# A change to a kernel

A Trainium2 kernel in Tile. Each change is traced through the code before it is run; then its result is given, and at the end why.

## The inputs

From the reference program:

~~~python
kernel_name = 'mk_perceiver_d2_seqx_r4_6a7776'
~~~

The reference program's inputs, by name, type and shape:

~~~text
x: float32 [16, 64, 256]
ctx_1024: float32 [16, 1024, 256]
L0_xattn_Wq: float32 [256, 16, 64]
L0_xattn_bq: float32 [16, 64]
L0_xattn_Wk: float32 [256, 16, 64]
L0_xattn_bk: float32 [16, 64]
L0_xattn_Wv: float32 [256, 16, 64]
L0_xattn_bv: float32 [16, 64]
L0_xattn_Wo: float32 [16, 64, 256]
L0_xattn_bo: float32 [256]
L0_attn_wq: float32 [256, 64]
L0_attn_bq: float32 [64]
L0_attn_wqc: float32 [64, 128]
L0_attn_bqc: float32 [128]
L0_attn_wqr: float32 [256, 128]
L0_attn_bqr: float32 [128]
L0_attn_wkv: float32 [256, 64]
L0_attn_bkv: float32 [64]
L0_attn_wkr: float32 [256, 128]
L0_attn_bkr: float32 [128]
L0_attn_wkc: float32 [64, 128]
L0_attn_bkc: float32 [128]
L0_attn_wv: float32 [64, 256]
L0_attn_bv: float32 [256]
L0_attn_wo: float32 [256, 256]
L0_attn_bo: float32 [256]
L0_ffn_theta: float32 [256, 256]
L0_ffn_phi: float32 [256, 256]
L0_ffn_theta_noise: float32 [256, 256]
L0_ffn_phi_noise: float32 [256, 256]
L1_xattn_gamma_x: float32 [256]
L1_xattn_beta_x: float32 [256]
L1_xattn_gamma_l: float32 [256]
L1_xattn_beta_l: float32 [256]
L1_xattn_Wq: float32 [256, 512]
L1_xattn_Wkv: float32 [256, 1024]
L1_xattn_Wo: float32 [512, 256]
L1_attn_Wq: float32 [256, 1024]
L1_attn_Wk: float32 [256, 1024]
L1_attn_Wv: float32 [256, 1024]
L1_attn_Wpost: float32 [1024, 256]
L1_ffn_Wr: float32 [256, 8]
L1_ffn_W1: float32 [8, 256, 1024]
L1_ffn_W2: float32 [8, 1024, 256]
~~~

## The kernel

This version passes the check below. Parts that the changes do not touch are left out, as marked.

~~~python
from contextlib import ExitStack
import concourse.bass as bass
import concourse.tile as tile
from concourse import mybir
from concourse.masks import make_identity
from concourse._compat import with_exitstack
F32 = mybir.dt.float32
AF = mybir.ActivationFunctionType
ALU = mybir.AluOpType
AX = mybir.AxisListType
P = 128
B, M, D = 16, 64, 256
NTOK = B * M
NT = NTOK // P
NC = D // P
N = 1024
NKT = N // P
EPS = 1e-5
MASKED = -3.0e38
TWO_PI = 6.283185307179586
# ... lines 21 to 28 stand in the diff
NROWB = 2048
A_WQ, A_WKV, A_WQR, A_WQRS, A_WKR, A_WKRS = 0, 64, 128, 256, 384, 512
K2_COS, K2_SIN, K2_CAUSAL, K2_HEAD, K2_HALF = 0, 64, 128, 192, 200
NK2 = 456
K6_TRI, K6_IOTA, K6_COL, K6_DESC, K6_SEL = 0, 128, 256, 257, 265
NK6 = 1289
@with_exitstack
def kernel_body(
    ctx: ExitStack,
    tc: tile.TileContext,
    x: bass.AP,
    context: bass.AP,
    cols_in: bass.AP,
    rows_in: bass.AP,
# ... lines 43 to 49 stand in the diff
    x_wv: bass.AP,
    x_wo: bass.AP,
    a_w1: bass.AP,
    a_w2: bass.AP,
    a_wo: bass.AP,
    f_w: bass.AP,
    l_wq: bass.AP,
    l_wkv: bass.AP,
    l_wo: bass.AP,
    s_wq: bass.AP,
    s_wk: bass.AP,
    s_wv: bass.AP,
    s_wo: bass.AP,
    m_wr: bass.AP,
    m_w1: bass.AP,
    m_w2: bass.AP,
    out: bass.AP,
):
    nc = tc.nc
    glob = ctx.enter_context(tc.tile_pool(name="glob", bufs=1))
    small = ctx.enter_context(tc.tile_pool(name="small", bufs=4))
    ps = ctx.enter_context(tc.tile_pool(name="ps", bufs=3, space=bass.MemoryType.PSUM))
    xs = glob.tile([P, NT, D], F32, tag="xs", name="xs")
    ident = glob.tile([P, P], F32, tag="ident", name="ident")
# ... lines 74 to 79 stand in the diff
        if n % 2:
            nc.scalar.copy(dst, src)
        else:
            nc.vector.tensor_copy(dst, src)
    def load_weight(pool, w, name):
        t = pool.tile([P, w.shape[0] // P, w.shape[1]], F32, tag="w", name=name)
        nc.gpsimd.dma_start(out=t, in_=w.rearrange("(c p) n -> p c n", p=P))
        return t
    def inverse_std(dst, var):
        nc.scalar.activation(dst, var, AF.Sqrt, bias=eps, scale=1.0)
        nc.vector.reciprocal(dst, dst)
    def layer_norm(pool, src, dst, key, n=NT):
        st = pool.tile([P, n, 6], F32, tag="ln_st", name=f"st_{key}")
        mv = pool.tile([P, n, 2], F32, tag="ln_mv", name=f"mv_{key}")
        rstd = pool.tile([P, n], F32, tag="ln_rstd", name=f"rstd_{key}")
        for t in range(n):
            nc.vector.bn_stats(st[:, t, :], src[:, t, :])
            nc.vector.bn_aggr(mv[:, t, :], st[:, t, :])
        inverse_std(rstd, mv[:, :, 1])
        for t in range(n):
            nc.vector.tensor_scalar(
                dst[:, t, :], src[:, t, :], mv[:, t, 0:1], rstd[:, t : t + 1],
                ALU.subtract, ALU.mult,
            )
    def turn_tile(pool, xn, key, gain=None, shift=None):
        hT = pool.tile([P, NC, P], F32, tag="hT", name=f"hT_{key}")
        pt = bank([P, NC, P], f"lnT_{key}")
        for c in range(NC):
            nc.tensor.transpose(pt[:, c, :], xn[:, 0, c * P : (c + 1) * P], ident)
        if gain is None:
            nc.vector.tensor_copy(hT, pt)
        else:
            for c in range(NC):
                nc.scalar.activation(
                    hT[:, c, :], pt[:, c, :], AF.Identity,
                    bias=cols[:, shift + c : shift + c + 1],
                    scale=cols[:, gain + c : gain + c + 1],
                )
        return hT
    def project_tile(dst, w, w0, m, hT):
        for c in range(NC):
            nc.tensor.matmul(
                dst, lhsT=w[:, c, w0 : w0 + m], rhs=hT[:, c, :],
                start=(c == 0), stop=(c == NC - 1),
            )
    def soft_exp(pool, s, n, key):
        nmax = small.tile([P, 1], F32, tag="nmax", name=f"nmax_{key}")
        nc.vector.tensor_reduce(nmax, s, AX.X, ALU.max, negate=True)
        pr = pool.tile([P, n], F32, tag="pr", name=f"pr_{key}")
        total = small.tile([P, 1], F32, tag="total", name=f"total_{key}")
        nc.scalar.activation(pr, s, AF.Exp, bias=nmax, scale=1.0, accum_out=total)
        return pr, total
    def soft_norm(pr, total, key):
# ... lines 133 to 156 stand in the diff
    make_identity(nc, ident)
    nc.gpsimd.memset(eps, EPS)
    wq1 = load_weight(wpool, x_wq, "wq1")
    ctx_tiles = {0: load_ctx(0)}
    wkT1 = load_weight(wpool, x_wk, "wkT1")
    nc.sync.dma_start(out=xs[:, 1:, :], in_=x3[:, 1:, :])
    rows = side.tile([P, NROW], F32, tag="rows", name="rows")
    k2 = side.tile([P, NK2], F32, tag="k2", name="k2")
# ... lines 165 to 171 left out
    def norm_x(t):
        xn_x[t] = x_h.tile([P, 1, D], F32, tag="xn_x", name=f"xn_x_{t}")
        layer_norm(x_h, xs[:, t : t + 1, :], xn_x[t], f"x_{t}", 1)
    norm_x(0)
    hT_x[0] = turn_tile(x_h, xn_x.pop(0), "x_0")
    with tc.tile_pool(name="x_start", bufs=1) as sp:
        rowsb = sp.tile([P, NROWB], F32, tag="rowsb", name="rowsb")
        nc.gpsimd.dma_start(out=rowsb, in_=rowsb_in.broadcast_to([P, NROWB]))
        wv1 = load_weight(wpool, x_wv, "wv1")
        ctx_tiles[1] = load_ctx(1)
        wo1 = load_weight(wpool, x_wo, "wo1")
        nc.gpsimd.dma_start(out=rows, in_=rows_in.broadcast_to([P, NROW]))
# ... lines 184 to 191 left out
        nc.gpsimd.tensor_tensor(
            prod, wq1, bk_row.unsqueeze(1).broadcast_to([P, NC, 1024]), ALU.mult
        )
        nc.vector.tensor_reduce(wqb, prod.rearrange("p c (h e) -> p c h e", e=64), AX.X, ALU.add)
        prod2 = sp.tile([P, 1024], F32, tag="prod2", name="x_prod2")
        nc.gpsimd.tensor_tensor(prod2, rowsb[:, R_XBQ : R_XBQ + 1024], bk_row, ALU.mult)
        nc.vector.tensor_reduce(bqk, prod2.rearrange("p (h e) -> p h e", e=64), AX.X, ALU.add)
        nc.vector.tensor_scalar(wqb, wqb, 0.125, None, ALU.mult)
        nc.vector.tensor_scalar(bqk, bqk, 0.125, None, ALU.mult)
        turns = sp.tile([P, NC, 2, D], F32, tag="turns", name="f_turns")
        for k in range(2):
            nc.gpsimd.tensor_tensor(
                wcs[:, :, k, :], fw[:, :, 2 * k, :], fw[:, :, 2 * k + 1, :], ALU.add
# ... lines 205 to 210 left out
        for part in (6.28125, 1.9350051879882812e-03, 3.0199160617950838e-07):
# ... lines 212 to 224 left out
    def small_stages(t):
        v = {}
        def norm(key):
            v["xn"] = a_one.tile([P, 1, D], F32, tag="xn", name=f"xn_{key}_{t}")
            layer_norm(a_one, xs[:, t : t + 1, :], v["xn"], f"{key}_{t}", 1)
        def turn(key):
            v["hT"] = turn_tile(a_one, v["xn"], f"{key}_{t}")
        def project():
            hT = v["hT"]
# ... lines 234 to 247 left out
            qT = a_one.tile([P, 2, P], F32, tag="qT", name=f"a_qT_{t}")
            kT = a_one.tile([P, 2, P], F32, tag="kT", name=f"a_kT_{t}")
# ... lines 250 to 286 left out
            v["oT"] = a_one.tile([P, 2, P], F32, tag="oT", name=f"a_oT_{t}")
# ... lines 288 to 299 left out
            pr = a_two.tile([P, 8, 64], F32, tag="pr", name=f"a_pr_{t}_{g}")
# ... lines 301 to 319 left out
            v["pT", g] = a_one.tile([P, 4, P], F32, tag="pT", name=f"a_pT_{t}_{g}")
# ... lines 321 to 369 left out
    st = ExitStack()
    two = st.enter_context(tc.tile_pool(name="x_two", bufs=2))
    one = st.enter_context(tc.tile_pool(name="x_one", bufs=1))
    ps_s = st.enter_context(tc.tile_pool(name="x_ps_s", bufs=2, space=bass.MemoryType.PSUM))
    ps_o = st.enter_context(tc.tile_pool(name="x_ps_o", bufs=1, space=bass.MemoryType.PSUM))
    NPAIR = 8
    NSTEP = B * NPAIR
    PER_TILE = 2 * NPAIR
    ctxT, qT, qk, kb, pT, acc, pct, oT, probs = {}, {}, {}, {}, {}, {}, {}, {}, {}
    def queries(t, g):
        if g == 0:
            qT[t] = one.tile([P, NPAIR, P], F32, tag="qT", name=f"x_qT_{t}")
        pq = bank([P, 4, P], f"x_pq_{t}_{g}")
        for j in range(4):
            i = 4 * g + j
            for c in range(NC):
                nc.tensor.matmul(
                    pq[:, j, :], lhsT=wq1[:, c, i * P : (i + 1) * P],
                    rhs=hT_x[t][:, c, :],
                    start=(c == 0), stop=(c == NC - 1),
                )
        for j in range(4):
            i = 4 * g + j
            nc.vector.tensor_scalar(
                qT[t][:, i, :], pq[:, j, :], cols[:, C_XBQ + i : C_XBQ + i + 1], 0.125,
                ALU.add, ALU.mult,
            )
    def key_bias(t):
        kb[t] = two.tile([P, 2, NPAIR], F32, tag="kb", name=f"x_kb_{t}")
        pb = bank([P, NPAIR, 2], f"x_pb_{t}")
# ... lines 400 to 436 left out
        pt = bank([P, 4, P], f"ctxT_{b}_{g}")
# ... lines 438 to 444 left out
    def scores(s):
        b, i = divmod(s, NPAIR)
        t, u = divmod(b, 2)
        sc = ps_s.tile([P, N], F32, tag="s", name=f"x_s_{s}")
        for n in range(2):
            for c in range(NC):
                nc.tensor.matmul(
                    sc[:, n * 512 : (n + 1) * 512],
                    lhsT=qk[t][:, c, u, 2 * i : 2 * i + 2, :].rearrange("p h q -> p (h q)"),
                    rhs=ctxT[b][:, c, n * 512 : (n + 1) * 512],
                    start=(c == 0), stop=(c == NC - 1),
                )
        nmax = small.tile([P, 1], F32, tag="nmax", name=f"nmax_x_{s}")
        nc.vector.tensor_reduce(nmax, sc, AX.X, ALU.max, negate=True)
        add = kb[t][:, u, i : i + 1]
        shift = small.tile([P, 1], F32, tag="shift", name=f"shift_x_{s}")
        nc.vector.scalar_tensor_tensor(shift, nmax, add, add, ALU.subtract, ALU.add)
        pr = two.tile([P, N], F32, tag="pr", name=f"pr_x_{s}")
        total = small.tile([P, 1], F32, tag="total", name=f"total_x_{s}")
        nc.scalar.activation(pr, sc, AF.Exp, bias=shift, scale=1.0, accum_out=total)
        probs[s] = pr, total
    def turn_probs(s):
        pr, total = probs.pop(s)
        soft_norm(pr, total, f"x_{s}")
        w, j = divmod(s, 2)
        if j == 0:
            pT[w] = two.tile([P, NKT, 2, P], F32, tag="pT", name=f"x_pT_{w}")
        for h in range(2):
            pt = bank([P, 4, P], f"x_pt_{s}_{h}")
            for k in range(4):
                kk = 4 * h + k
                nc.tensor.transpose(pt[:, k, :], pr[:, kk * P : (kk + 1) * P], ident)
            copy(h, pT[w][:, 4 * h : 4 * h + 4, j, :], pt)
    def gather(w, c):
        b, j = divmod(w, NPAIR // 2)
        t, u = divmod(b, 2)
        if u == 0 and j == 0 and c == 0:
            pct[t] = one.tile([P, NC, 16, P], F32, tag="pct", name=f"x_pct_{t}")
        if c == 0:
            acc[w] = ps_o.tile([P, NC, 4, M], F32, tag="o", name=f"x_po_{w}")
        for k in range(NKT):
            nc.tensor.matmul(
                acc[w][:, c], lhsT=ctx_tiles[b][k // 4][:, k % 4, c * P : (c + 1) * P],
                rhs=pT[w][:, k], start=(k == 0), stop=(k == NKT - 1),
            )
        if c == NC - 1:
            nc.scalar.copy(
                pct[t][:, :, 4 * j : 4 * j + 4, u * M : (u + 1) * M], acc.pop(w)
            )
            del pT[w]
    def values(t, g):
        if g == 0:
            oT[t] = one.tile([P, NPAIR, P], F32, tag="oT", name=f"x_oT_{t}")
        pv = bank([P, 4, P], f"x_pv_{t}_{g}")
        for j in range(4):
            i = 4 * g + j
            for c in range(NC):
                for h in range(2):
                    e0 = i * P + 64 * h
                    nc.tensor.matmul(
                        pv[64 * h : 64 * h + 64, j, :], lhsT=wv1[:, c, e0 : e0 + 64],
                        rhs=pct[t][:, c, 2 * i + h, :],
                        start=(c == 0), stop=(c == NC - 1),
                    )
        bv = cols[:, C_XBV + 4 * g : C_XBV + 4 * g + 4]
        nc.vector.tensor_tensor(
            oT[t][:, 4 * g : 4 * g + 4, :], pv, bv.unsqueeze(2).broadcast_to([P, 4, P]), ALU.add
        )
    def output(t):
        po = bank([P, D], f"x_out_{t}")
        for i in range(NPAIR):
            nc.tensor.matmul(
                po, lhsT=oT[t][:, i, :], rhs=wo1[:, i, :],
                start=(i == 0), stop=(i == NPAIR - 1),
            )
        nc.vector.tensor_tensor(xs[:, t, :], po, xs[:, t, :], ALU.add)
        nc.gpsimd.tensor_tensor(
            xs[:, t, :], xs[:, t, :], rows[:, R_XBO : R_XBO + D], ALU.add
        )
    for g in range(2):
        queries(0, g)
    for g in range(4):
        turn_context(0, g)
    for g in range(4):
        absorb(0, g)
    key_bias(0)
    scores(0)
    pieces = []
    for s in range(NSTEP):
        b, i = divmod(s, NPAIR)
# ... lines 535 to 540 stand in the diff
        if s >= 2:
            gather((s - 2) // 2, s % 2)
        if b + 1 < B and i % 2 == 0:
            turn_context(b + 1, i // 2)
        if t and at in (2, 3):
            values(t - 1, at - 2)
        if t and at == 4:
            output(t - 1)
            pieces = small_stages(t - 1)
        elif pieces:
            pieces.pop(0)()
        if t + 1 < NT:
            if at == 5:
                norm_x(t + 1)
                hT_x[t + 1] = turn_tile(x_h, xn_x.pop(t + 1), f"x_{t + 1}")
            elif at in (7, 8):
                queries(t + 1, at - 7)
            elif at == 9:
                key_bias(t + 1)
            elif 10 <= at < 14:
                absorb(t + 1, at - 10)
    assert not pieces
    for c in range(NC):
        gather(NSTEP // 2 - 1, c)
    for g in range(2):
        values(NT - 1, g)
    output(NT - 1)
    pieces = small_stages(NT - 1)
    st.close()
    stx.close()
# ... lines 571 to 627 stand in the diff
            if hh >= NHALF:
                return
            if g == 0:
                cnT[hh] = two.tile([P, NC, 512], F32, tag="cnT", name=f"l_cnT_{hh}")
            pt = bank([P, NC, 2, P], f"l_pt_{qq}")
# ... lines 633 to 643 stand in the diff
                return
            b, n = divmod(hh, 2)
            at = slice(n * 512, (n + 1) * 512)
            for i in (2 * g, 2 * g + 1):
                kr2 = kT[b, i, n] = kp.tile([P, 512], F32, tag="kT", name=f"l_kT_{b}_{i}_{n}")
                pk = bank([P, 512], f"l_pk_{kk}_{i}")
                for c in range(NC):
                    nc.tensor.matmul(
                        pk, lhsT=wkv4[:, c, i * P : (i + 1) * P], rhs=cnT[hh][:, c, :],
# ... lines 653 to 659 stand in the diff
                    nc.sync.dma_start(
                        out=ks[32 * r : 32 * r + 32, :], in_=kr[32 * o : 32 * o + 32, :]
                    )
# ... lines 663 to 769 stand in the diff
                nc.tensor.matmul(
                    po, lhsT=oT[t][:, i, :], rhs=wo4[:, i, :],
                    start=(i == 0), stop=(i == NPAIR - 1),
                )
            nc.vector.tensor_tensor(xs[:, t, :], po, xs[:, t, :], ALU.add)
# ... lines 775 to 789 stand in the diff
            issue_one()
            keys(kk)
            if kk % 2 == 0:
# ... lines 793 to 805 stand in the diff
                gather((s - 2) // 2, s % 2)
            turn_context(s + 6)
            keys(s + 5)
            issue_one()
            if t and at == 2:
# ... lines 811 to 828 stand in the diff
    wo5 = load_weight(wpool, s_wo, "wo5")
    hT = stw.enter_context(tc.tile_pool(name="hT", bufs=1)).tile([P, NC, NTOK], F32, tag="hT", name="hT")
    def transpose_tokens(src, key):
        for n in range(2):
            for c in range(NC):
                pt = bank([P, 4, P], f"lnT_{key}_{n}_{c}")
                for k in range(4):
                    nc.tensor.transpose(
                        pt[:, k, :], src[:, 4 * n + k, c * P : (c + 1) * P], ident
                    )
                copy(c, hT[:, c, n * 512 : (n + 1) * 512], pt.rearrange("p k t -> p (k t)"))
    def project(dst, w, w0, m, rhs_n):
        for c in range(NC):
            nc.tensor.matmul(
                dst, lhsT=w[:, c, w0 : w0 + m], rhs=hT[:, c, rhs_n * 512 : (rhs_n + 1) * 512],
                start=(c == 0), stop=(c == NC - 1),
            )
    with ExitStack() as st:
        one = st.enter_context(tc.tile_pool(name="s_one", bufs=1))
        two = st.enter_context(tc.tile_pool(name="s_two", bufs=2))
        ps_s = st.enter_context(tc.tile_pool(name="s_ps_s", bufs=1, space=bass.MemoryType.PSUM))
        NPAIR = 8
        xn = one.tile([P, NT, D], F32, tag="xn", name="xn5")
        layer_norm(one, xs, xn, "s")
        transpose_tokens(xn, "s")
        qbd = one.tile([P, NPAIR, 8, P], F32, tag="qbd", name="s_qbd")
        nc.gpsimd.memset(qbd, 0.0)
        oT = one.tile([P, NPAIR, NTOK], F32, tag="oT", name="s_oT")
        scored = {}
        def projections(n):
            kT = one.tile([P, NPAIR, 512], F32, tag="kT", name=f"s_kT_{n}")
            v = one.tile([P, 4, 1024], F32, tag="v", name=f"s_v_{n}")
            for i in range(NPAIR):
                pq = bank([P, 512], f"s_pq_{n}_{i}")
                project(pq, wq5, i * P, P, n)
                for h in range(2):
                    r = slice(64 * h, 64 * h + 64)
                    copy(h, qbd[r, i, :, r], pq[r].rearrange("p (b q) -> p b q", q=M))
                pk = bank([P, 512], f"s_pk_{n}_{i}")
                project(pk, wk5, i * P, P, n)
                nc.vector.tensor_scalar(kT[:, i, :], pk, 0.125, None, ALU.mult)
            for k in range(4):
                t = 4 * n + k
                for j in range(2):
                    pv = bank([P, 512], f"s_pv_{n}_{k}_{j}")
                    for c in range(NC):
                        nc.tensor.matmul(
                            pv, lhsT=hT[:, c, t * P : (t + 1) * P],
# ... lines 877 to 881 left out
        def self_scores(t, kT):
            k = t % 4
            sc = ps_s.tile([P, 1536], F32, tag="s", name=f"s_s_{t}")
# ... lines 885 to 893 left out
            pr = two.tile([P, 16, M], F32, tag="pr", name=f"s_pr_{t}")
# ... lines 895 to 899 left out
        def self_attend(t, v):
            k = t % 4
            pr = scored.pop(t)
# ... lines 903 to 906 left out
            for g in range(2):
                pt = bank([P, 4, P], f"s_pt_{t}_{g}")
# ... lines 909 to 913 left out
                pT = two.tile([P, 4, P], F32, tag="pT", name=f"s_pT_{t}_{g}")
# ... lines 915 to 946 left out
    NE, FF = m_w1.shape[0], m_w1.shape[2]
# ... lines 948 to 952 left out
    with ExitStack() as st:
        one = st.enter_context(tc.tile_pool(name="m_one", bufs=1))
        two = st.enter_context(tc.tile_pool(name="m_two", bufs=2))
# ... lines 956 to 962 left out
        xn = one.tile([P, NT, D], F32, tag="xn", name="xn6")
# ... lines 964 to 991 left out
        pr = bank([P, NT, NE], "m_rank")
        nc.tensor.matmul(pr, lhsT=k6[:, K6_TRI : K6_TRI + P], rhs=flat, start=True, stop=True)
        pn = bank([P, NT, NE], "m_count")
        nc.tensor.matmul(pn, lhsT=ones, rhs=flat, start=True, stop=True)
        before = one.tile([P, NT, NE], F32, tag="before", name="m_before")
        slot = one.tile([P, NT, NE], F32, tag="slot", name="m_slot")
# ... lines 998 to 1030 left out
        for e in range(NE):
# ... lines 1032 to 1043 left out
            for n in range(2):
                pb = bank([P, 512], f"m_pb_{e}_{n}")
                nc.tensor.matmul(
                    pb, lhsT=k6[0:NE, K6_SEL + e * P : K6_SEL + (e + 1) * P],
# ... lines 1048 to 1073 left out
def _constants(np):
    f = np.float32
    def rope(length, dim):
        inv = f(1.0) / f(10000.0) ** (np.arange(0, dim, 2, dtype=f) / f(dim))
        freqs = np.arange(length, dtype=f)[:, None] * inv[None, :]
        emb = np.concatenate([freqs, freqs], axis=-1)
        sign = np.where(np.arange(dim) < dim // 2, f(-1.0), f(1.0))
        return np.cos(emb).astype(f), (np.sin(emb) * sign).astype(f)
    row, feat = np.arange(P), np.arange(D)
    k2 = np.zeros((P, NK2), f)
    cos, sin = rope(M, P)
    k2[:, K2_COS : K2_COS + 64] = cos.T
    k2[:, K2_SIN : K2_SIN + 64] = sin.T
    k2[:, K2_CAUSAL : K2_CAUSAL + 64] = np.where(
        np.arange(M)[None, :] <= row[:, None] % M, f(0.0), f(MASKED)
    )
    k2[:, K2_HEAD : K2_HEAD + 8] = row[:, None] // 16 == np.arange(8)[None, :]
    k2[:, K2_HALF : K2_HALF + D] = (feat[None, :] // 16) % 2 == row[:, None] // 64
    k4 = np.concatenate([np.concatenate([a.T, a.T], axis=0) for a in rope(N, 64)], axis=1)
    k6 = np.zeros((P, NK6), f)
# ... lines 1094 to 1096 left out
    k6[:, K6_DESC : K6_DESC + 8] = 8 - np.arange(8)
    for e in range(8):
        k6[e, K6_SEL + e * P : K6_SEL + (e + 1) * P] = 1.0
    return k2, np.ascontiguousarray(k4), k6
def _layout(np, a):
    def columns(v, n):
        v = np.reshape(v, (-1,))
        return v.reshape(n, -1).T
    def tall(v):
        c = np.zeros((P, 1), np.float32)
        c[: v.size, 0] = v
        return c
    def swapped(w):
        return np.concatenate([w[..., P // 2 :], w[..., : P // 2]], axis=-1)
    cols = np.concatenate(
        [
            columns(a["L0_xattn_bq"], 8),
            columns(a["L0_xattn_bv"], 8),
            tall(a["L0_attn_bq"]),
            tall(a["L0_attn_bkv"]),
            tall(a["L0_attn_bqc"]),
            tall(a["L0_attn_bkc"]),
            tall(a["L0_attn_bqr"]),
            tall(swapped(a["L0_attn_bqr"])),
            tall(a["L0_attn_bkr"]),
# ... lines 1122 to 1127 stand in the diff
    rows = np.concatenate(
        [
            a["L0_xattn_bo"],
            a["L0_attn_bv"],
            a["L0_attn_bo"],
        ]
    )[None, :]
# ... lines 1135 to 1143 stand in the diff
        ("x", a["x"].reshape(NTOK, D)),
        ("context", a["ctx_1024"]),
        ("cols", cols),
        ("rows", rows),
# ... lines 1148 to 1154 stand in the diff
        ("x_wv", a["L0_xattn_Wv"].reshape(D, -1)),
        ("x_wo", a["L0_xattn_Wo"].reshape(-1, D)),
        (
            "a_w1",
            np.concatenate(
                [a["L0_attn_wq"], a["L0_attn_wkv"], wqr, swapped(wqr), wkr, swapped(wkr)], axis=1
            ),
        ),
        ("a_w2", np.concatenate([a["L0_attn_wqc"], a["L0_attn_wkc"], a["L0_attn_wv"]], axis=1)),
        ("a_wo", a["L0_attn_wo"]),
        (
            "f_w",
            np.concatenate(
# ... lines 1168 to 1176 left out
        ("l_wq", a["L1_xattn_Wq"]),
        ("l_wkv", a["L1_xattn_Wkv"]),
        ("l_wo", a["L1_xattn_Wo"]),
# ... lines 1180 to 1187 left out
def kernel(**inputs):
# ... lines 1189 to 1195 left out
    for name, a in _layout(_np, {k: _np.asarray(v) for k, v in inputs.items()}):
        a = _np.ascontiguousarray(a)
        arrays[f"in_{name}_dram"] = a
        args.append(
# ... lines 1200 to 1208 left out
~~~

## The check

Each version is built for the chip and then run in the instruction-level simulator with its race detector on. The run must end, and the outputs must be finite and agree with the reference within bounds. A version can fail by a data race, a semaphore race, a deadlock, NaN or inf, wrong values, a read of memory that it has not written, or a refusal by the build. The simulator fills memory that was never written with NaN and refuses most reads of bytes that still belong to an earlier tile. Tile gives a tile its slot at its first write; tiles of one tag take their slots in the order in which the code first writes them, while other ready work may be reordered; a deadlock over slots is found when the kernel is built.

## Change 1, to the kernel above

~~~diff
--- before.py
+++ after.py
@@ -21,8 +21,8 @@
 ROUND = 12582912.0
 C_XBQ, C_XBV = 0, 8
 C_BQ, C_BKV, C_BQC, C_BKC, C_BQR, C_BQRS, C_BKR, C_BKRS = range(16, 24)
-C_GL, C_BL = 24, 26
-NCOL = 28
+C_GL, C_BL, C_GX, C_BX = 24, 26, 28, 30
+NCOL = 32
 R_XBO, R_BV, R_BO = 0, 256, 512
 NROW = 768
 R_XBK, R_XBQ = 0, 1024
@@ -43,7 +43,6 @@
     rowsb_in: bass.AP,
     k2_in: bass.AP,
     k4_in: bass.AP,
-    rows4_in: bass.AP,
     k6_in: bass.AP,
     x_wq: bass.AP,
     x_wk: bass.AP,
@@ -74,6 +73,7 @@
     cols = glob.tile([P, NCOL], F32, tag="cols", name="cols")
     eps = glob.tile([P, 1], F32, tag="eps", name="eps")
     cstat = glob.tile([P, B * NKT, 2], F32, tag="cstat", name="cstat")
+    cshift, crstd = cstat[:, :, 0], cstat[:, :, 1]
     def bank(shape, name):
         return ps.tile(shape, F32, tag="p", name=name)
     def copy(n, dst, src):
@@ -133,24 +133,25 @@
         inv = small.tile([P, 1], F32, tag="inv", name=f"inv_{key}")
         nc.vector.reciprocal(inv, total)
         nc.vector.tensor_scalar(pr, pr, inv, None, ALU.mult)
+    wpool = ctx.enter_context(tc.tile_pool(name="wbig", bufs=4))
+    stc = ExitStack()
+    cpool = stc.enter_context(tc.tile_pool(name="ctx", bufs=6))
     stx = ExitStack()
-    wpool = stx.enter_context(tc.tile_pool(name="wx", bufs=4))
-    cpool = stx.enter_context(tc.tile_pool(name="ctx", bufs=6))
     x_h = stx.enter_context(tc.tile_pool(name="x_h", bufs=2))
     early = ExitStack()
     side = early.enter_context(tc.tile_pool(name="side", bufs=1, side="right"))
     a_one = early.enter_context(tc.tile_pool(name="a_one", bufs=1, side="right"))
     a_two = early.enter_context(tc.tile_pool(name="a_two", bufs=2, side="right"))
+    def load_half(pool, b, h, name, t=None):
+        if t is None:
+            t = pool.tile([P, 4, D], F32, tag="ctx", name=f"{name}_{b}_{h}")
+        nc.sync.dma_start(
+            out=t,
+            in_=context[b, h * 512 : (h + 1) * 512, :].rearrange("(t p) d -> p t d", p=P),
+        )
+        return t
     def load_ctx(b):
-        halves = []
-        for h in range(2):
-            t = cpool.tile([P, 4, D], F32, tag="ctx", name=f"ctx_{b}_{h}")
-            nc.sync.dma_start(
-                out=t,
-                in_=context[b, h * 512 : (h + 1) * 512, :].rearrange("(t p) d -> p t d", p=P),
-            )
-            halves.append(t)
-        return halves
+        return [load_half(cpool, b, h, "ctx") for h in range(2)]
     x3 = x.rearrange("(t p) d -> p t d", p=P)
     nc.sync.dma_start(out=xs[:, 0, :], in_=x3[:, 0, :])
     nc.sync.dma_start(out=cols, in_=cols_in)
@@ -535,6 +536,24 @@
         t, at = divmod(s, PER_TILE)
         if i == 2 and b + 2 < B:
             ctx_tiles[b + 2] = load_ctx(b + 2)
+        if s == NSTEP - PER_TILE + 2:
+            wkv4 = load_weight(wpool, l_wkv, "wkv4")
+            wqo4 = wpool.tile([P, NC, 1024], F32, tag="w", name="wqo4")
+            nc.gpsimd.dma_start(
+                out=wqo4[:, 0, :].rearrange("p (c n) -> p c n", c=NC),
+                in_=l_wq.rearrange("(c p) n -> p c n", p=P),
+            )
+            nc.gpsimd.dma_start(
+                out=wqo4[:, 1, :].rearrange("p (c n) -> p c n", n=D),
+                in_=l_wo.rearrange("(c p) n -> p c n", p=P),
+            )
+            raw = {hh: load_half(cpool, hh // 2, hh % 2, "l_ctx") for hh in range(2)}
+        if s == NSTEP - 6:
+            raw[2] = load_half(cpool, 1, 0, "l_ctx")
+            inverse_std(crstd, crstd)
+            nc.vector.scalar_tensor_tensor(
+                cshift, cshift, -1.0, crstd, ALU.mult, ALU.mult
+            )
         if s + 1 < NSTEP:
             scores(s + 1)
         turn_probs(s)
@@ -571,57 +590,40 @@
     with ExitStack() as st:
         one = st.enter_context(tc.tile_pool(name="l_one", bufs=1))
         two = st.enter_context(tc.tile_pool(name="l_two", bufs=2))
-        cnp = st.enter_context(tc.tile_pool(name="l_cn", bufs=6))
+        prp = st.enter_context(tc.tile_pool(name="l_pr", bufs=3))
         kp = st.enter_context(tc.tile_pool(name="l_k", bufs=10))
-        cpool = st.enter_context(tc.tile_pool(name="l_ctx", bufs=3))
-        ps_s = st.enter_context(tc.tile_pool(name="l_ps_s", bufs=1, space=bass.MemoryType.PSUM))
+        ps_s = st.enter_context(tc.tile_pool(name="l_ps_s", bufs=2, space=bass.MemoryType.PSUM))
         ps_o = st.enter_context(tc.tile_pool(name="l_ps_o", bufs=1, space=bass.MemoryType.PSUM))
         NPAIR = 4
         NSTEP = B * NPAIR
         NHALF = 2 * B
         PER_TILE = 2 * NPAIR
-        NK = N + M
-        wkv4 = one.tile([P, NC, 1024], F32, tag="wkv4", name="wkv4")
-        nc.gpsimd.dma_start(out=wkv4, in_=l_wkv.rearrange("(c p) n -> p c n", p=P))
-        k4 = one.tile([P, 2, N], F32, tag="k4", name="k4")
+        k4 = wpool.tile([P, 2, N], F32, tag="w", name="k4")
         nc.sync.dma_start(out=k4, in_=k4_in.rearrange("p (u n) -> p u n", u=2))
-        grow = one.tile([P, 4, D], F32, tag="grow", name="grow")
-        nc.sync.dma_start(
-            out=grow, in_=rows4_in.rearrange("o (k d) -> o k d", k=4).broadcast_to([P, 4, D])
+        spare = wpool.tile([P, 2, 4, D], F32, tag="w", name="l_ctx_spare")
+        wq4 = wqo4[:, 0, :].rearrange("p (c n) -> p c n", c=NC)
+        wo4 = wqo4[:, 1, :].rearrange("p (c n) -> p c n", n=D)
+        eps2 = one.tile([P, 1], F32, tag="eps2", name="l_eps2")
+        nc.gpsimd.memset(eps2, EPS * EPS)
+        blx = one.tile([P, NC], F32, tag="blx", name="l_blx")
+        nc.vector.tensor_tensor(
+            blx, cols[:, C_BL : C_BL + NC], cols[:, C_BX : C_BX + NC], ALU.subtract
         )
-        wq4 = one.tile([P, NC, 512], F32, tag="wq4", name="wq4")
-        nc.gpsimd.dma_start(out=wq4, in_=l_wq.rearrange("(c p) n -> p c n", p=P))
-        wo4 = one.tile([P, 4, D], F32, tag="wo4", name="wo4")
-        nc.gpsimd.dma_start(out=wo4, in_=l_wo.rearrange("(c p) n -> p c n", p=P))
-        crstd = one.tile([P, B * NKT], F32, tag="crstd", name="crstd")
-        inverse_std(crstd, cstat[:, :, 1])
-        raw, cn, cnT, kT, qbd, klat, pT, acc, pct, oT, probs = ({} for _ in range(11))
+        cnT, kT, qT, vlat, pT, acc, pct, oT, probs = ({} for _ in range(9))
         xn, hT = {}, {}
         def fetch(hh):
-            if hh in raw or hh >= NHALF:
-                return
-            t = cpool.tile([P, 4, D], F32, tag="ctx", name=f"l_ctx_{hh}")
-            b, h = divmod(hh, 2)
-            nc.sync.dma_start(
-                out=t, in_=context[b, h * 512 : (h + 1) * 512, :].rearrange("(t p) d -> p t d", p=P)
-            )
-            raw[hh] = t
+            if hh not in raw and hh < NHALF:
+                b, h = divmod(hh, 2)
+                raw[hh] = load_half(cpool, b, h, "l_ctx", spare[:, hh // 4 % 2] if hh % 4 == 3 else None)
         def normalise(qq):
             hh, g = divmod(qq, 2)
             if hh >= NHALF:
                 return
-            if g == 0:
-                cn[hh] = cnp.tile([P, 4, D], F32, tag="cn", name=f"l_cn_{hh}")
             for k in (2 * g, 2 * g + 1):
                 at = 4 * hh + k
-                nc.vector.tensor_scalar(
-                    cn[hh][:, k, :], raw[hh][:, k, :], cstat[:, at, 0:1], crstd[:, at : at + 1],
-                    ALU.subtract, ALU.mult,
-                )
-            part = cn[hh][:, 2 * g : 2 * g + 2, :]
-            for k, op in ((0, ALU.mult), (1, ALU.add)):
-                nc.gpsimd.tensor_tensor(
-                    part, part, grow[:, k, :].unsqueeze(1).broadcast_to([P, 2, D]), op
+                nc.scalar.activation(
+                    raw[hh][:, k, :], raw[hh][:, k, :], AF.Identity,
+                    bias=cshift[:, at : at + 1], scale=crstd[:, at : at + 1],
                 )
         def turn_context(qq):
             hh, g = divmod(qq, 2)
@@ -633,11 +635,25 @@
             for c in range(NC):
                 for k in range(2):
                     nc.tensor.transpose(
-                        pt[:, c, k, :], cn[hh][:, 2 * g + k, c * P : (c + 1) * P], ident
+                        pt[:, c, k, :], raw[hh][:, 2 * g + k, c * P : (c + 1) * P], ident
                     )
-            nc.scalar.copy(
-                cnT[hh][:, :, g * 256 : (g + 1) * 256].rearrange("p c (k t) -> p c k t", k=2), pt
-            )
+            for c in range(NC):
+                nc.scalar.activation(
+                    cnT[hh][:, c, g * 256 : (g + 1) * 256],
+                    pt[:, c].rearrange("p k t -> p (k t)"), AF.Identity,
+                    scale=cols[:, C_GX + c : C_GX + c + 1],
+                )
+        bkv = one.tile([P, 8], F32, tag="bkv", name="l_bkv")
+        def shifts():
+            pb = bank([P, 8], "l_pb")
+            for i in range(8):
+                for c in range(NC):
+                    nc.tensor.matmul(
+                        pb[:, i : i + 1], lhsT=wkv4[:, c, i * P : (i + 1) * P],
+                        rhs=cols[:, C_BX + c : C_BX + c + 1],
+                        start=(c == 0), stop=(c == NC - 1),
+                    )
+            nc.vector.tensor_copy(bkv, pb)
         def keys(kk):
             hh, g = divmod(kk, 2)
             if hh >= NHALF:
@@ -653,7 +669,7 @@
                         start=(c == 0), stop=(c == NC - 1),
                     )
                 kr = two.tile([P, 512], F32, tag="kr", name=f"l_kr_{kk}_{i}")
-                nc.scalar.copy(kr, pk)
+                nc.scalar.activation(kr, pk, AF.Identity, bias=bkv[:, i : i + 1])
                 ks = two.tile([P, 512], F32, tag="ks", name=f"l_ks_{kk}_{i}")
                 for r in range(4):
                     o = r ^ 1
@@ -663,107 +679,175 @@
                 nc.vector.tensor_tensor(kr2, kr, k4[:, 0, at], ALU.mult)
                 nc.gpsimd.tensor_tensor(ks, ks, k4[:, 1, at], ALU.mult)
                 nc.vector.tensor_tensor(kr2, kr2, ks, ALU.add)
+        mv_l = {}
+        def latent_stats(t):
+            st6 = two.tile([P, 6], F32, tag="ln_st", name=f"st_l_{t}")
+            mv_l[t] = two.tile([P, 2], F32, tag="ln_mv", name=f"mv_l_{t}")
+            nc.vector.bn_stats(st6, xs[:, t, :])
+            nc.vector.bn_aggr(mv_l[t], st6)
         def latents(t):
-            xn[t] = two.tile([P, 1, D], F32, tag="xn", name=f"l_xn_{t}")
-            layer_norm(two, xs[:, t : t + 1, :], xn[t], f"l0_{t}", 1)
-            layer_norm(two, xn[t], xn[t], f"l1_{t}", 1)
-            hT[t] = turn_tile(two, xn[t], f"l_{t}", C_GL, C_BL)
-            for k, op in ((2, ALU.mult), (3, ALU.add)):
-                nc.gpsimd.tensor_tensor(xn[t][:, 0, :], xn[t][:, 0, :], grow[:, k, :], op)
+            rstd = two.tile([P, 1], F32, tag="ln_rstd", name=f"rstd_l_{t}")
+            mv = mv_l.pop(t)
+            nc.scalar.activation(rstd, mv[:, 1:2], AF.Sqrt, bias=eps2, scale=1.0 + EPS)
+            nc.vector.reciprocal(rstd, rstd)
+            xn[t] = two.tile([P, D], F32, tag="xn", name=f"l_xn_{t}")
+            nc.vector.tensor_scalar(
+                xn[t], xs[:, t, :], mv[:, 0:1], rstd, ALU.subtract, ALU.mult
+            )
+        def turn_latents(t):
+            pt = bank([P, NC, P], f"lnT_l_{t}")
+            for c in range(NC):
+                nc.tensor.transpose(pt[:, c, :], xn[t][:, c * P : (c + 1) * P], ident)
+            hT[t] = one.tile([P, 2, NC, P], F32, tag="hT", name=f"hT_l_{t}")
+            for k in range(2):
+                for c in range(NC):
+                    nc.scalar.activation(
+                        hT[t][:, k, c, :], pt[:, c, :], AF.Identity,
+                        bias=cols[:, C_BL + c : C_BL + c + 1] if k == 0 else blx[:, c : c + 1],
+                        scale=cols[:, C_GL + c : C_GL + c + 1],
+                    )
+        klat = one.tile([P, NPAIR, 2, P], F32, tag="klat", name="l_klat")
+        nc.gpsimd.memset(klat, 0.0)
         def queries(t):
-            qbd[t] = two.tile([P, NPAIR, 2, P], F32, tag="qbd", name=f"l_qbd_{t}")
-            nc.gpsimd.memset(qbd[t], 0.0)
-            pq = bank([P, NPAIR, P], f"l_pq_{t}")
-            for i in range(NPAIR):
-                for c in range(NC):
-                    nc.tensor.matmul(
-                        pq[:, i, :], lhsT=wq4[:, c, i * P : (i + 1) * P], rhs=hT[t][:, c, :],
-                        start=(c == 0), stop=(c == NC - 1),
+            qT[t] = two.tile([P, NPAIR, P], F32, tag="qT", name=f"l_qT_{t}")
+            for w, key in ((wq4, "pq"), (wkv4, "pkl")):
+                pq = bank([P, NPAIR, P], f"l_{key}_{t}")
+                for i in range(NPAIR):
+                    for c in range(NC):
+                        nc.tensor.matmul(
+                            pq[:, i, :], lhsT=w[:, c, i * P : (i + 1) * P], rhs=hT[t][:, 0, c, :],
+                            start=(c == 0), stop=(c == NC - 1),
+                        )
+                if key == "pq":
+                    nc.scalar.mul(qT[t], pq, 0.125)
+                else:
+                    for h in range(2):
+                        r = slice(64 * h, 64 * h + 64)
+                        copy(h, klat[r, :, h, :], pq[r])
+        def latent_values(t):
+            vlat[t] = two.tile([P, 512], F32, tag="vlat", name=f"l_vlat_{t}")
+            pv = bank([P, 512], f"l_pvl_{t}")
+            for c in range(NC):
+                nc.tensor.matmul(
+                    pv, lhsT=hT[t][:, 1, c, :], rhs=wkv4[:, c, 512:1024],
+                    start=(c == 0), stop=(c == NC - 1),
+                )
+            nc.scalar.copy(vlat[t], pv)
+        plat = [
+            one.tile([P, 2 * NPAIR, P], F32, tag=f"plat{k}", name=f"l_plat_{k}") for k in range(2)
+        ]
+        for k in range(2):
+            nc.gpsimd.memset(plat[k], 0.0)
+        def scores(w):
+            b, g = divmod(w, 2)
+            t, u = divmod(b, 2)
+            at = slice(u * M, (u + 1) * M)
+            sc = [ps_s.tile([P, N], F32, tag="s", name=f"l_s_{w}_{h}") for h in range(2)]
+            sl = bank([P, 2, M], f"l_sl_{w}")
+            for j in range(2):
+                nc.tensor.matmul(
+                    sl[64 * j : 64 * j + 64], lhsT=qT[t][:, 2 * g + j, at],
+                    rhs=klat[:, 2 * g + j, :, at], start=True, stop=True,
+                )
+            for n in range(2):
+                for j in range(2):
+                    k = kT.pop((b, 2 * g + j, n))
+                    for h in range(2):
+                        r = slice(64 * h, 64 * h + 64)
+                        nc.tensor.matmul(
+                            sc[h][64 * j : 64 * j + 64, n * 512 : (n + 1) * 512],
+                            lhsT=qT[t][r, 2 * g + j, at], rhs=k[r, :], start=True, stop=True,
+                        )
+            nmax = small.tile([P, 2], F32, tag="nmax2", name=f"nmax_l_{w}")
+            nmaxl = small.tile([P, 2], F32, tag="nmaxl", name=f"nmaxl_l_{w}")
+            nc.vector.tensor_reduce(nmaxl, sl, AX.X, ALU.max, negate=True)
+            total = small.tile([P, 2], F32, tag="total2", name=f"total_l_{w}")
+            totall = small.tile([P, 2], F32, tag="totall", name=f"totall_l_{w}")
+            prl = two.tile([P, 2, M], F32, tag="prl", name=f"prl_l_{w}")
+            pr = []
+            for h in range(2):
+                one_h = slice(h, h + 1)
+                nc.vector.tensor_reduce(nmax[:, one_h], sc[h], AX.X, ALU.max, negate=True)
+                nc.vector.tensor_tensor(nmax[:, one_h], nmax[:, one_h], nmaxl[:, one_h], ALU.min)
+                pr.append(prp.tile([P, N], F32, tag="pr", name=f"pr_l_{w}_{h}"))
+                nc.scalar.activation(
+                    pr[h], sc[h], AF.Exp, bias=nmax[:, one_h], scale=1.0, accum_out=total[:, one_h]
+                )
+                nc.scalar.activation(
+                    prl[:, h, :], sl[:, h, :], AF.Exp, bias=nmax[:, one_h], scale=1.0,
+                    accum_out=totall[:, one_h],
+                )
+            probs[w] = pr, prl, total, totall
+        def turn_probs(s):
+            w, h = divmod(s, 2)
+            b, g = divmod(w, 2)
+            t, u = divmod(b, 2)
+            pr, prl, total, totall = probs[w]
+            if h == 0:
+                nc.vector.tensor_tensor(total, total, totall, ALU.add)
+                nc.vector.reciprocal(total, total)
+                pT[w] = two.tile([P, NKT, 2, P], F32, tag="pT", name=f"l_pT_{w}")
+            nc.vector.tensor_scalar(pr[h], pr[h], total[:, h : h + 1], None, ALU.mult)
+            for e in range(2):
+                pt = bank([P, 4, P], f"l_ptp_{s}_{e}")
+                for k in range(4):
+                    kk = 4 * e + k
+                    nc.tensor.transpose(pt[:, k, :], pr[h][:, kk * P : (kk + 1) * P], ident)
+                copy(e, pT[w][:, 4 * e : 4 * e + 4, h, :], pt)
+            if h == 1:
+                nc.vector.tensor_tensor(
+                    prl, prl, total.unsqueeze(2).broadcast_to([P, 2, M]), ALU.mult
+                )
+                pt = bank([P, 2, M], f"l_ptl_{w}")
+                nc.tensor.transpose(
+                    pt.rearrange("p j q -> p (j q)"), prl.rearrange("p h k -> p (h k)"), ident
+                )
+                for e in range(2):
+                    copy(
+                        e,
+                        plat[t % 2][64 * u : 64 * u + 64, :, u * M : (u + 1) * M].rearrange(
+                            "p (i h) q -> p i h q", h=2
+                        )[:, 2 * g : 2 * g + 2, e, :],
+                        pt[64 * e : 64 * e + 64],
                     )
-            for h in range(2):
-                r = slice(64 * h, 64 * h + 64)
-                nc.scalar.mul(
-                    qbd[t][r, :, :, r], pq[r].rearrange("p i (u q) -> p i u q", q=M), 0.125
-                )
-            klat[t] = two.tile([P, NPAIR, P], F32, tag="klat", name=f"l_klat_{t}")
-            pk = bank([P, NPAIR, P], f"l_pkl_{t}")
-            for i in range(NPAIR):
-                for c in range(NC):
-                    nc.tensor.matmul(
-                        pk[:, i, :], lhsT=wkv4[:, c, i * P : (i + 1) * P], rhs=hT[t][:, c, :],
-                        start=(c == 0), stop=(c == NC - 1),
-                    )
-            nc.vector.tensor_copy(klat[t], pk)
-        def scores(s):
-            b, i = divmod(s, NPAIR)
+                del probs[w]
+        def gather(w, c):
+            b, g = divmod(w, 2)
             t, u = divmod(b, 2)
-            sc = ps_s.tile([P, 1536], F32, tag="s", name=f"l_s_{s}")
-            for n in range(3):
-                nc.tensor.matmul(
-                    sc[:, n * 512 : (n + 1) * 512] if n < 2 else sc[:, N:NK],
-                    lhsT=qbd[t][:, i, u, :],
-                    rhs=kT.pop((b, i, n)) if n < 2
-                    else klat[t][:, i, u * M : (u + 1) * M],
-                    start=True, stop=True,
-                )
-            probs[s] = soft_exp(two, sc[:, :NK], NK, f"l_{s}")
-        plat = [
-            [one.tile([P, 2, P], F32, tag=f"plat{u}{w}", name=f"l_plat_{u}_{w}") for w in range(2)]
-            for u in range(2)
-        ]
-        for u in range(2):
-            for w in range(2):
-                nc.gpsimd.memset(plat[u][w], 0.0)
-        def turn_probs(s):
-            pr, total = probs.pop(s)
-            soft_norm(pr, total, f"l_{s}")
-            w, j = divmod(s, 2)
-            u = (s // NPAIR) % 2
-            if j == 0:
-                pT[w] = two.tile([P, NKT, 2, P], F32, tag="pT", name=f"l_pT_{w}")
-            for h in range(2):
-                pt = bank([P, 4, P], f"l_pt_{s}_{h}")
-                for k in range(4):
-                    kk = 4 * h + k
-                    nc.tensor.transpose(pt[:, k, :], pr[:, kk * P : (kk + 1) * P], ident)
-                copy(h, pT[w][:, 4 * h : 4 * h + 4, j, :], pt)
-            pt = bank([64, P], f"l_ptl_{s}")
-            nc.tensor.transpose(pt, pr[:, N:NK], ident)
-            nc.vector.tensor_copy(plat[u][w % 2][64 * u : 64 * u + 64, j, :], pt)
-        def gather(w, c):
-            b, j = divmod(w, NPAIR // 2)
-            t, u = divmod(b, 2)
-            if u == 0 and j == 0 and c == 0:
+            if w % 4 == 0 and c == 0:
                 pct[t] = one.tile([P, NC, 8, P], F32, tag="pct", name=f"l_pct_{t}")
             if c == 0:
                 acc[w] = ps_o.tile([P, NC, 4, M], F32, tag="o", name=f"l_po_{w}")
             f = slice(c * P, (c + 1) * P)
             for k in range(NKT):
                 nc.tensor.matmul(
-                    acc[w][:, c], lhsT=cn[2 * b + k // 4][:, k % 4, f], rhs=pT[w][:, k],
-                    start=(k == 0), stop=False,
-                )
-            nc.tensor.matmul(
-                acc[w][:, c], lhsT=xn[t][:, 0, f], rhs=plat[u][w % 2], start=False, stop=True
+                    acc[w][:, c], lhsT=raw[2 * b + k // 4][:, k % 4, f], rhs=pT[w][:, k],
+                    start=(k == 0), stop=(k == NKT - 1),
+                )
+            nc.scalar.activation(
+                pct[t][:, c, 4 * g : 4 * g + 4, u * M : (u + 1) * M], acc[w][:, c], AF.Identity,
+                scale=cols[:, C_GX + c : C_GX + c + 1],
             )
             if c == NC - 1:
-                nc.scalar.copy(
-                    pct[t][:, :, 4 * j : 4 * j + 4, u * M : (u + 1) * M], acc.pop(w)
-                )
-                del pT[w]
+                del pT[w], acc[w]
         def values(t):
             oT[t] = one.tile([P, NPAIR, P], F32, tag="oT", name=f"l_oT_{t}")
             pv = bank([P, NPAIR, P], f"l_pv_{t}")
             for i in range(NPAIR):
-                for c in range(NC):
+                for c in range(NC + 1):
                     for h in range(2):
-                        e0 = 512 + i * P + 64 * h
+                        e0 = i * P + 64 * h
+                        slot = 4 * (i // 2) + 2 * h + i % 2
                         nc.tensor.matmul(
-                            pv[64 * h : 64 * h + 64, i, :], lhsT=wkv4[:, c, e0 : e0 + 64],
-                            rhs=pct[t][:, c, 2 * i + h, :],
-                            start=(c == 0), stop=(c == NC - 1),
+                            pv[64 * h : 64 * h + 64, i, :],
+                            lhsT=wkv4[:, c, 512 + e0 : 576 + e0] if c < NC
+                            else vlat[t][:, e0 : e0 + 64],
+                            rhs=pct[t][:, c, slot, :] if c < NC else plat[t % 2][:, 2 * i + h, :],
+                            start=(c == 0), stop=(c == NC),
                         )
-            nc.vector.tensor_copy(oT[t], pv)
+            nc.vector.tensor_tensor(
+                oT[t], pv, bkv[:, 4:8].unsqueeze(2).broadcast_to([P, NPAIR, P]), ALU.add
+            )
         def output(t):
             po = bank([P, D], f"l_out_{t}")
             for i in range(NPAIR):
@@ -775,15 +859,16 @@
         def issue_one():
             if pieces:
                 pieces.pop(0)()
-        for hh in range(3):
-            fetch(hh)
+        fetch(3)
+        latent_stats(0)
         latents(0)
+        shifts()
         for qq in range(2):
             normalise(qq)
             turn_context(qq)
         issue_one()
+        turn_latents(0)
         queries(0)
-        fetch(3)
         for qq in range(2, 7):
             normalise(qq)
         for kk in range(5):
@@ -793,13 +878,15 @@
                 for qq in (kk + 2, kk + 3):
                     if qq < 6:
                         turn_context(qq)
+            if kk == 1:
+                latent_values(0)
         scores(0)
         for s in range(NSTEP):
             t, at = divmod(s, PER_TILE)
             if s % 2 == 0:
                 fetch((s + 8) // 2)
-            if s + 1 < NSTEP:
-                scores(s + 1)
+            if s % 2 and s + 1 < NSTEP:
+                scores((s + 1) // 2)
             turn_probs(s)
             normalise(s + 7)
             if s >= 2:
@@ -811,18 +898,25 @@
                 values(t - 1)
             if t and at == 3:
                 output(t - 1)
-            if t + 1 < NT and at == 3:
-                latents(t + 1)
-            if t + 1 < NT and at == 5:
-                queries(t + 1)
+            if t + 1 < NT:
+                if at == 2:
+                    latent_stats(t + 1)
+                elif at == 3:
+                    latents(t + 1)
+                elif at == 4:
+                    turn_latents(t + 1)
+                elif at == 5:
+                    queries(t + 1)
+                elif at == 6:
+                    latent_values(t + 1)
         assert not pieces
         for c in range(NC):
             gather(NSTEP // 2 - 1, c)
         values(NT - 1)
         output(NT - 1)
     early.close()
+    stc.close()
     stw = ctx.enter_context(ExitStack())
-    wpool = stw.enter_context(tc.tile_pool(name="wbig", bufs=4))
     wq5 = load_weight(wpool, s_wq, "wq5")
     wk5 = load_weight(wpool, s_wk, "wk5")
     wv5 = load_weight(wpool, s_wv, "wv5")
@@ -1122,6 +1216,8 @@
             tall(swapped(a["L0_attn_bkr"])),
             columns(a["L1_xattn_gamma_l"], 2),
             columns(a["L1_xattn_beta_l"], 2),
+            columns(a["L1_xattn_gamma_x"], 2),
+            columns(a["L1_xattn_beta_x"], 2),
         ],
         axis=1,
     )
@@ -1135,9 +1231,6 @@
     rowsb = np.concatenate(
         [np.reshape(a["L0_xattn_bk"], (-1,)), np.reshape(a["L0_xattn_bq"], (-1,))]
     )[None, :]
-    rows4 = np.concatenate(
-        [a["L1_xattn_gamma_x"], a["L1_xattn_beta_x"], a["L1_xattn_gamma_l"], a["L1_xattn_beta_l"]]
-    )[None, :]
     k2, k4, k6 = _constants(np)
     wqr, wkr = a["L0_attn_wqr"], a["L0_attn_wkr"]
     return [
@@ -1148,7 +1241,6 @@
         ("rowsb", rowsb),
         ("k2", k2),
         ("k4", k4),
-        ("rows4", rows4),
         ("k6", k6),
         ("x_wq", a["L0_xattn_Wq"].reshape(D, -1)),
         ("x_wk", a["L0_xattn_Wk"].reshape(D, -1).T),
~~~

### Trace

**Step 1. Hunks in order.**
- Constants: C_GX=28, C_BX=30, NCOL=32. The argument `rows4_in` goes.
- `cshift, crstd` become views of the two columns of `cstat`.
- `wpool` (4 slots, tag w) now lives to the end. `cpool` (6 slots, tag ctx) moves to `stc`. `load_half` is new.
- x loop: at s=114 it loads `wkv4`, `wqo4`, raw[0] and raw[1]. At s=122 it loads raw[2] and finishes the statistics.
- L pools: `prp` 3, `ps_s` 2. `k4` and `spare` sit in tag w; `eps2` and `blx` are new.
- `normalise` works in place and `turn_context` scales by gamma. `shifts` makes `bkv`, which `keys` adds.
- Latents are split in three. `klat` and `hT` have one slot; `qT` and `vlat` are new.
- `scores` goes per w with `sl`, `sc[0]`, `sc[1]`. `plat`, `gather` and `values` are reindexed.
- Schedule, `stc.close()`, host columns and host list follow.

**Step 2. Host layout.** Columns: 8+8+8 singles = 24, then gamma_l 24, beta_l 26, gamma_x 28, beta_x 30, ending at 32. That equals NCOL. `rows4` leaves both the signature and the list at the same position.

**Step 3. Weight slots.** wq1, wkT1, wv1 and wo1 fill the four. Is wq1 free at s=114? `queries(7, 1)` runs at s=96+8=104. wkT1 presumably serves `absorb`, last at s=109 (its body is left out). k4 then needs wv1, last read by `values(7, 1)`, and spare needs wo1, last read by `output(7)`; both stand earlier in the code. wq5 to wo5 follow after the L readers. In `wqo4`, 2·512 = 1024 and 4·256 = 1024 elements fit their halves.

**Step 4. Context slots.** At s=114 b=14, and tiles 13, 14 and 15 hold six slots. The last gather of b=13 is w=55, c=1, at s=113, so raw[0] and raw[1] get slots. The last gather of b=14 is w=59 at s=121, so raw[2] at s=122 does too. In L, hh=3 goes to spare[:,0]; 4, 5 and 6 use the rest. `fetch(8)` at s=8 needs hh=0, whose last gather (w=1) is at s=5. `fetch(11)` at s=14 rewrites spare[:,0], last read at s=9. `fetch(14)` at s=20 needs hh=6, read until s=17. All readers come first.

**Step 5. Statistics.** `inverse_std(crstd, crstd)` at s=122 needs all of `cstat`. Its writers are in left-out lines; if they stand in `turn_context`, the last call is b=15, g=3 at s=118. Then -mean·rstd gives `cshift`, and Identity(x·rstd + cshift) equals the old subtract and multiply.

**Step 6. Fold of beta.** Keys: W^T(gamma·xhat) + W^T·beta, added before the rotation by `bias=bkv[:, i : i + 1]`. `shifts()` precedes `keys`. Values: the context share lacks beta_x, the latent share uses beta_l-beta_x, and `bkv[:, 4:8]` adds it once with weight one, because `total` includes `totall`. Partition 64h+e of column 4+i is feature 512+128i+64h+e, as in `pv`. The double norm: v/(v+e)+e times (v+e) gives v(1+e)+e², matching `scale=1.0 + EPS` and `eps2`.

**Step 7. Feeding order.** `normalise` covers qq 0-6, then s+7; `turn_context(s+6)` uses qq normalised one trip earlier. For kT, five `keys` calls fill 10 slots. `scores(0)` pops kk=0 and 2, then `keys(5)` takes two. At s=1 `scores(1)` pops kk=1 and 3 before `keys(6)`. At s=3 `scores(2)` needs kk=4 and 6, both present. At s=7 `scores(4)` needs kk=8 and 10; kk=10 came at s=5.

**Step 8. Scores.** PSUM: 3 + 2·2 + 1 = 8 banks. `sc[h]` takes rows 64h from partitions 64h of both `qT` and `k`. Could two row tiles meet in one bank? The Trainium skill's PSUM page forbids that, but h=0 and h=1 write separate tiles. The j halves share a row tile and lie in other quadrants. `sl` uses K=128 with `klat` zero off its head, so both heads separate. Min of two negated maxima is the shared shift.

**Step 9. Single `klat`.** `queries(t+1)` rewrites it at at=5. The last `scores` of tile t is w=4t+3, at s=8t+5, earlier in that same trip. The next reader is at s=8t+7. The order holds. `hT` is rewritten at at=4, after the last read at at=6 of the tile before.

**Step 10. Probability tiles.** pr: scores(0) takes slots 0 and 1. At s=1 pr1_0 takes slot 2 and pr1_1 needs pr0_0, freed by `turn_probs(0)`. At s=3 pr0_1 and pr1_0 are free. prl: w and w+1 fill two slots; w+2 comes at s=2w+3, after `turn_probs(2w+1)`. pT: w-2 ends at s=2w-1.

**Step 11. Indices.** The transpose of prl gives partition (h,k), free (j,q). It lands in plat rows 64u, slot 2(2g+j)+e, columns uM; the rest stays zero from the memset. pT is ordered h, j, q, so acc index is 2h+j and pct slot is 4g+2h+j, which is `4 * (i // 2) + 2 * h + i % 2`. plat[t%2] is next written a tile after `values(t)`.

**Step 12. The accumulator bank.** `acc[w][:, 0]` is read by ScalarE while the c=1 matmuls target the same bank. Both are one tile, so the framework serialises them; the PSUM page says start clears bits only, so column data of c=0 survives anyway.

**Step 13. pct with one slot.** `gather` now writes pct at c=0: at s=8(t+1)+2 the activation into pct[t+1] stands before `values(t)`, which still reads pct[t]. Is that a cycle? The activation must wait for those matmuls. `values(t)` needs pct[t], plat, vlat and a bank in tag order. The banks between belong to `turn_context(s+6)` and `keys(s+5)`, neither reading pct[t+1] or the blocked acc. Their cnT slot (hh=8 over hh=6, read until s=8) and kT slots are free. So the work is ready and may go ahead of the activation; no edge returns. The x stage has the same inversion at at=3, consistent with the scheduler resolving it.

**Step 14. Space.** L stage: old pools 42.5+56.5+24+20+12 = 155 KiB; new 32+24+24+43+12+20 = 155. After attention, `wbig` keeps 32 KiB that `stw` may formerly have released. The moe pools and any `stw.close()` are left out, so that total cannot be formed.

**Step 15. Weighing.** No printed line leads to a failure. The riskiest new access is the c=0 write of pct, closed by `values` depending on nothing behind it. What remains is unseen moe space and the slot order of pct. The forecast is that the version passes.

Verdict before the run: it passes the check (chance of passing: 80 in 100).

### Result

The version passed the check. It also gave the right result on a Trainium2 chip.

## Why change 1 passed

A near version failed with a data race:

~~~text
PsumBankConflict: PSUM bank conflict (core 0): PE WRITE(l_sl_0_8407) and the earlier PE WRITE(l_sl_0_8407) both use PSUM bank 2, partitions 0-31, and nothing orders them: the earlier instruction is PE instruction #4024 and engine PE is only synchronized with PE instructions through #4019. PSUM collision: two Tensor Engine matmuls from different row tiles (stationary operands at SBUF partitions 0 and 64, tiling mode 64x64) write the same PSUM bank quadrant (partitions 0-63 and 0-63) without ordering. The PE array runs different row tiles of one tiling mode concurrently; on trn2 this is NRT error 1004 (PSUM_COLLISION) at 4 or more fp32 columns per matmul and silently wrong sums at 1-2 columns. [cut]
~~~

From that version to this one (the hunks that bear on the fault; one other is left out):

~~~diff
--- before.py
+++ after.py
@@ -707,7 +707,8 @@
                         scale=cols[:, C_GL + c : C_GL + c + 1],
                     )
+        klat = one.tile([P, NPAIR, 2, P], F32, tag="klat", name="l_klat")
+        nc.gpsimd.memset(klat, 0.0)
         def queries(t):
             qT[t] = two.tile([P, NPAIR, P], F32, tag="qT", name=f"l_qT_{t}")
-            klat[t] = two.tile([P, NPAIR, P], F32, tag="klat", name=f"l_klat_{t}")
             for w, key in ((wq4, "pq"), (wkv4, "pkl")):
                 pq = bank([P, NPAIR, P], f"l_{key}_{t}")
@@ -721,5 +722,7 @@
                     nc.scalar.mul(qT[t], pq, 0.125)
                 else:
-                    nc.vector.tensor_copy(klat[t], pq)
+                    for h in range(2):
+                        r = slice(64 * h, 64 * h + 64)
+                        copy(h, klat[r, :, h, :], pq[r])
         def latent_values(t):
             vlat[t] = two.tile([P, 512], F32, tag="vlat", name=f"l_vlat_{t}")
@@ -742,12 +745,9 @@
             sc = [ps_s.tile([P, N], F32, tag="s", name=f"l_s_{w}_{h}") for h in range(2)]
             sl = bank([P, 2, M], f"l_sl_{w}")
-            def lat(h):
-                r = slice(64 * h, 64 * h + 64)
-                for j in range(2):
-                    nc.tensor.matmul(
-                        sl[64 * j : 64 * j + 64, h, :], lhsT=qT[t][r, 2 * g + j, at],
-                        rhs=klat[t][r, 2 * g + j, at], start=True, stop=True,
-                    )
-            lat(0)
+            for j in range(2):
+                nc.tensor.matmul(
+                    sl[64 * j : 64 * j + 64], lhsT=qT[t][:, 2 * g + j, at],
+                    rhs=klat[:, 2 * g + j, :, at], start=True, stop=True,
+                )
             for n in range(2):
                 for j in range(2):
@@ -759,5 +759,4 @@
                             lhsT=qT[t][r, 2 * g + j, at], rhs=k[r, :], start=True, stop=True,
                         )
-            lat(1)
             nmax = small.tile([P, 2], F32, tag="nmax2", name=f"nmax_l_{w}")
             nmaxl = small.tile([P, 2], F32, tag="nmaxl", name=f"nmaxl_l_{w}")
~~~

The easiest place to break was the latent score tile `sl`, whose `[P, 2, M]` fp32 holds both heads in one PSUM bank. In the near version, `lat(0)` and `lat(1)` took operands `qT[t][r, ...]` and `klat[t][r, ...]` at partitions 0 and 64. Both wrote `sl[64 * j : 64 * j + 64, h, :]`, that is, the same quadrants at other columns. The message names exactly this: two writes of `l_sl_0_8407`, stationary operands at SBUF partitions 0 and 64, bank 2, nothing ordering them. Placing the score matmuls between the two calls ordered nothing.

This version contracts over all 128 partitions: `lhsT=qT[t][:, 2 * g + j, at]`, `rhs=klat[:, 2 * g + j, :, at]`. `nc.gpsimd.memset(klat, 0.0)` and `klat[r, :, h, :]` keep the other head's rows zero, so one matmul per j yields both heads. The two remaining matmuls write partitions 0-63 and 64-127, never a common quadrant. `sc[h]` still uses half row tiles, but each h has its own tile.

The rule comes from the message and from the Trainium skill's PSUM page: different row tiles may not write one bank quadrant at the same time. Queue order on the Tensor Engine does not prevent it.

The trace in hindsight. The forecast was right. Step 8 decided it: it put the row-tile question, closed `sc[h]` by separate tiles and `sl` by K=128 with zeros off the head.

Recounted: the kT order (kk=8 and 10 for `scores(4)`), klat's rewrite at s=8t+5, and both space sums of 155 KiB.

Step 5 rested on left-out writers of `cstat`, step 3 on the unseen body of `absorb`, and step 14 left the moe space open. Step 13 leaned partly on assumed scheduler freedom. The pass settles that the build finds space and no slot cycle, also for the early write of `pct`. Step 15 ranked that write as riskiest, while the near run shows `sl` was at least as exposed.

To carry over. When a change splits a matmul's contraction over partition halves, list every output written from different row tiles and check that no two share a PSUM bank and quadrant. If they must share one, a full 128-row contraction with the other head's rows zeroed, as here, removes the second row tile.
